# A change to a kernel

A Trainium2 kernel in Tile for eight cores. Each change is traced through the code before it is run; then its result is given, and at the end why.

## The inputs

From the reference program:

~~~python
kernel_name = 'mk_prb_d1_jaxref_r4_ecfbfb'
def setup_float32(seed: int=0):
    np.random.seed(seed)
    _w = jnp.asarray
    def _L0_attn_setup():
        import jax, jax.numpy as jnp
        import numpy as np
        DIM = 512
        HIDDEN = 704
        EPS = 1e-05
        key = jax.random.key(0)
        ks = jax.random.split(key, 8)
        B, T = (4, 512)
        x = jax.random.normal(ks[0], (B, T, DIM), dtype=jnp.float32)
        Wk = jax.random.normal(ks[1], (HIDDEN, DIM), dtype=jnp.float32) / np.sqrt(DIM)
        Wr = jax.random.normal(ks[2], (HIDDEN, DIM), dtype=jnp.float32) / np.sqrt(DIM)
        Wv = jax.random.normal(ks[3], (DIM, HIDDEN), dtype=jnp.float32) / np.sqrt(HIDDEN)
        time_mix_k = jnp.ones((DIM,), dtype=jnp.float32)
        time_mix_r = jnp.ones((DIM,), dtype=jnp.float32)
        time_decay = jax.random.uniform(ks[4], (HIDDEN,), dtype=jnp.float32, minval=-0.1, maxval=-0.01)
        ln_gamma = jnp.ones((DIM,), dtype=jnp.float32)
        ln_beta = jnp.zeros((DIM,), dtype=jnp.float32)
        return {'x': x, 'time_mix_k': time_mix_k, 'time_mix_r': time_mix_r, 'Wk': Wk, 'Wr': Wr, 'Wv': Wv, 'time_decay': time_decay, 'ln_gamma': ln_gamma, 'ln_beta': ln_beta}
    _L0_attn_in = _L0_attn_setup()
    def _L0_ffn_setup():
        import jax, jax.numpy as jnp
        import numpy as np
        key = jax.random.key(0)
        k1, k2, k3, k4, k5 = jax.random.split(key, 5)
        B, L, H, N = (2, 512, 512, 2048)
        x = jax.random.normal(k1, (B, L, H), dtype=jnp.float32)
        W0 = jax.random.normal(k2, (N, H), dtype=jnp.float32) * (1.0 / np.sqrt(H))
        bias0 = jax.random.normal(k3, (N,), dtype=jnp.float32) * 0.02
        W1 = jax.random.normal(k4, (H, N), dtype=jnp.float32) * (1.0 / np.sqrt(N))
        bias1 = jax.random.normal(k5, (H,), dtype=jnp.float32) * 0.02
        return {'x': x, 'W0': W0, 'bias0': bias0, 'W1': W1, 'bias1': bias1}
    _L0_ffn_in = _L0_ffn_setup()
    _d = {'L0_attn_x': _L0_attn_in['x'], 'L0_attn_time_mix_k': _L0_attn_in['time_mix_k'], 'L0_attn_time_mix_r': _L0_attn_in['time_mix_r'], 'L0_attn_Wk': _L0_attn_in['Wk'], 'L0_attn_Wr': _L0_attn_in['Wr'], 'L0_attn_Wv': _L0_attn_in['Wv'], 'L0_attn_time_decay': _L0_attn_in['time_decay'], 'L0_attn_ln_gamma': _L0_attn_in['ln_gamma'], 'L0_attn_ln_beta': _L0_attn_in['ln_beta'], 'L0_ffn_W0': _L0_ffn_in['W0'], 'L0_ffn_bias0': _L0_ffn_in['bias0'], 'L0_ffn_W1': _L0_ffn_in['W1'], 'L0_ffn_bias1': _L0_ffn_in['bias1']}
    _x0 = _d['L0_attn_x']
    _d['L0_attn_x'] = jax.random.normal(jax.random.fold_in(jax.random.key(0), 1), (4, 1024, 512), dtype=_x0.dtype)
    del _x0
    return _d
def setup_inputs():
    return {k: jnp.asarray(v).astype(jnp.bfloat16) for k, v in setup_float32(0).items()}
~~~

## The kernel

This version passes the check below.

~~~python
import math
from concourse import mybir
import concourse.bass as bass
from concourse.libnrt import (
    PhysicalAddress,
    get_dma_mask_from_physical,
    logical_to_physical_core_id,
)
F32 = mybir.dt.float32
BF = mybir.dt.bfloat16
AF = mybir.ActivationFunctionType
ALU = mybir.AluOpType
POOL = mybir.EngineType.Pool
SP = mybir.EngineType.SP
EPS = 1e-5
ARMS = 256
QUAD = ("core_b", "hbm")
def input_shard_spec():
    return {
        "L0_attn_x": (("core_a", "core_b"), "hbm", None),
        "L0_ffn_W0": (QUAD, None),
        "L0_ffn_bias0": (QUAD,),
        "L0_ffn_W1": (None, QUAD),
        "L0_attn_Wk": (None, QUAD),
        "L0_attn_Wr": (None, QUAD),
        "L0_attn_Wv": (QUAD, None),
    }
def route(arm, src_rank, dst_rank):
    base = arm.logical - arm.logical % 8
    dst = logical_to_physical_core_id(base + dst_rank, arm.node_id_4)
    src = logical_to_physical_core_id(base + src_rank, arm.node_id_4)
    pa = PhysicalAddress.from_phys(dst, node_id=arm.node_id_4)
    return dict(pid=pa.pnc, routing_id=pa.rid, dma_engine_mask=get_dma_mask_from_physical(src, dst))
def width(arm, src_rank, dst_rank):
    return bin(route(arm, src_rank, dst_rank)["dma_engine_mask"]).count("1")
def parts(arm, src_rank, dst_ranks, dsts, srcs, sems):
    ways = [route(arm, src_rank, d) for d in dst_ranks]
    mask = 0xFFFF
    for w in ways:
        mask &= w["dma_engine_mask"]
    bits = [b for b in range(16) if mask >> b & 1]
    n = len(ways)
    cut = [len(bits) * i // n for i in range(n + 1)]
    return [
        bass.RemoteDMATransfer(
            dma_engine_mask=sum(1 << b for b in bits[cut[i] : cut[i + 1]]),
            srcs=[srcs[i]],
            dsts=[bass.Dst(dsts[i], rid=w["routing_id"], pnc=w["pid"], write_sem=sems[i].sem)],
        )
        for i, w in enumerate(ways)
    ]
def kernel(tc, ins, outs):
    with tc.manual_schedule():
        body(tc, ins, outs)
def body(tc, ins, outs):
    nc = tc.nc
    out = outs[0]
    x = ins["L0_attn_x"]
    Wk, Wr, Wv = ins["L0_attn_Wk"], ins["L0_attn_Wr"], ins["L0_attn_Wv"]
    W0, W1 = ins["L0_ffn_W0"], ins["L0_ffn_W1"]
    o = out.rearrange("b t c -> (b t) c").rearrange("(r a p) c -> r p a c", r=8, p=128)
    G = [list(range(8))]
    HJ = [128] * 5 + [64]
    STORES = [(0, 0, 128, 0, 512, 2), (1, 0, 128, 0, 512, 2), (2, 0, 128, 0, 256, 1), (2, 0, 128, 256, 512, 1)]
    STORES += [(3, t, t + 64, c, c + 256, 1) for c in (0, 256) for t in (0, 64)]
    GRP = [[(0, 8)]] * 7 + [[(0, 4), (4, 8)]]
    V, S_, T, P = nc.vector, nc.scalar, nc.tensor, nc.gpsimd
    with (
        tc.sbuf_pool(name="sb", bufs=1) as sb,
        tc.sbuf_pool(name="wk", bufs=4) as wk,
        tc.psum_pool(name="pm", bufs=5) as pm,
        tc.psum_pool(name="pt", bufs=3) as pt,
    ):
        def new(shape, dt, name):
            return sb.tile(shape, dt, name=name)
        xt = new([128, 4, 512], BF, "xt")
        prm, b00 = new([128, 128], BF, "prm"), new([128, 4], F32, "b00")
        w0s = new([128, 4, 512], BF, "w0s")
        wks, wrs = new([128, 6, 128], BF, "wks"), new([128, 6, 128], BF, "wrs")
        w1s, wvs = new([128, 4, 512], BF, "w1s"), new([128, 768], BF, "wvs")
        bc = new([128, 3, 512], BF, "bc")
        idn, warm = new([128, 128], BF, "idn"), new([128, 512], BF, "warm")
        nhalf, zst = new([128, 4], F32, "nhalf"), new([128, 4], F32, "zst")
        sout, sin = [new([128, 4], F32, f"sout{g}") for g in range(2)], [new([128, 4], F32, f"sin{g}") for g in range(2)]
        mv, rs, sd, eps = new([128, 4, 2], F32, "mv"), new([128, 4], F32, "rs"), new([128, 4], F32, "sd"), new([128, 1], F32, "eps")
        xn = new([128, 4, 512], BF, "xn")
        pc, wd, ee = new([128, 32], F32, "pc"), new([128, 6], F32, "wd"), new([128, 6], F32, "ee")
        w0T = [new([128, 2052], BF, f"w0T{d}") for d in range(4)]
        w1T = [new([128, 2048], BF, f"w1T{d}") for d in range(4)]
        wkT, wrT, wvT = new([128, 2880], BF, "wkT"), new([128, 2880], BF, "wrT"), new([128, 3072], BF, "wvT")
        wko, wro, wvo = new([128, 704], BF, "wko"), new([128, 704], BF, "wro"), new([128, 768], BF, "wvo")
        xT, xs = new([128, 4, 512], BF, "xT"), new([128, 4, 512], BF, "xs")
        xk, xr = new([128, 4, 512], BF, "xk"), new([128, 4, 512], BF, "xr")
        edge, halo = new([128, 2, 4], BF, "edge"), new([128, 4], BF, "halo")
        land = new([128, 4, 8, 512], BF, "land")
        DT = new([128, 16, 512], BF, "DT")
        rk, S, rr, A = (new([128, 6, 512], BF, n) for n in ("rk", "S", "rr", "A"))
        bb, xb = new([128, 512], BF, "bb"), new([128, 4, 512], BF, "xb")
        xv = x[0].rearrange("(a p) c -> p a c", p=128)
        w0v = W0[:, :].rearrange("(a p) c -> p a c", p=128)
        for a in range(2):
            nc.sync.dma_start(out=xt[:, a, :], in_=xv[:, a, :])
        for n in range(4):
            nc.sync.dma_start(out=w0s[:, n, :], in_=w0v[:, n, :])
        for a in range(2, 4):
            nc.sync.dma_start(out=xt[:, a, :], in_=xv[:, a, :])
        V.memset(eps[:], EPS)
        V.memset(nhalf[:], -0.5)
        V.memset(warm[:], 0.0)
        tiny = wk.tile([128, 1], F32, name="tiny")
        S_.activation(tiny[:], eps[:], AF.Sqrt)
        P.memset(prm[:], 0.0)
        P.memset(idn[:], 0.0)
        P.affine_select(out=idn[:], in_=idn[:], pattern=[[-1, 128]], compare_op=ALU.not_equal, fill=1.0, base=0, channel_multiplier=1)
        P.memset(wvs[:, 704:768], 0.0)
        for t in (wks, wrs):
            P.memset(t[64:128, 5, :], 0.0)
        td = ins["L0_attn_time_decay"]
        def load_kr(s, w):
            nc.sync.dma_start(out=s[:, 0:5, :], in_=w[0:640, :].rearrange("(a p) c -> p a c", p=128))
            nc.sync.dma_start(out=s[0:64, 5, :], in_=w[640:704, :])
        nc.sync.dma_start(out=w0T[0][:, 2048:2052], in_=ins["L0_ffn_bias0"][:].rearrange("(a p) -> p a", p=128))
        load_kr(wks, Wk)
        load_kr(wrs, Wr)
        nc.sync.dma_start(out=prm[0:4, :], in_=ins["L0_attn_time_mix_k"][:].rearrange("(a p) -> a p", p=128))
        nc.sync.dma_start(out=prm[4:8, :], in_=ins["L0_attn_time_mix_r"][:].rearrange("(a p) -> a p", p=128))
        nc.sync.dma_start(out=prm[8:13, :], in_=td[0:640].rearrange("(a p) -> a p", p=128))
        nc.sync.dma_start(out=prm[13:14, 0:64], in_=td[640:704].rearrange("(a p) -> a p", p=64))
        nc.sync.dma_start(out=wvs[:, 0:704], in_=Wv[:, :])
        P.memset(zst[:], 0.0)
        for g in range(2):
            P.memset(sout[g][:], 0.0)
        P.memset(xs[:, :, 0:1], 0.0)
        P.memset(A[:, 5, :], 0.0)
        P.memset(ee[:], math.e)
        pw = pm.tile([128, 512], F32, name="mm")
        for _ in range(6):
            T.matmul(pw[:], lhsT=warm[:, 0:128], rhs=warm[:], start=True, stop=True)
        shared = [halo[:], land[:], wkT[:], wrT[:], wvT[:]] + [t[:] for t in sin + w0T[1:] + w1T[1:]]
        with tc.collective(replica_groups=G, shared_outs=shared, sems=9 + sum(q[1] > 1 for g in GRP for q in g)) as cc_:
            s_k, s_st0, s_st1, s_r, s_v, s_w1, s_loc, s_w0, s_w023 = cc_.sems[0:9]
            s_state = [s_st0, s_st1]
            free = list(cc_.sems[9:])
            s_out = [[free.pop() if q[1] > 1 else None for q in g] for g in GRP]
            def quad(r, d):
                return r - r % 4 + (r + d) % 4
            def spread(arm, dst, src, sem):
                r = arm.logical % 8
                ds = (1, 2, 3, 0)
                n = src.shape[1]
                cc_.remote_dma_fused(parts(arm, r, [quad(r, d) for d in ds], [dst[:, r % 4 * n : r % 4 * n + n]] * 4, [src[:]] * 4, [sem] * 4), local_sem=s_loc)
            def rotate(arm, tiles, d, sem):
                r = arm.logical % 8
                cc_.remote_dma(tiles[d][:], tiles[0][:], remote_sem=sem, local_sem=s_loc, **route(arm, r, quad(r, d)))
            sts = {}
            def stats(a):
                sts[a] = wk.tile([128, 6], F32, name="st")
                V.bn_stats(sts[a][:], xt[:, a, :])
            def aggr(a):
                V.bn_aggr(mv[:, a, :], sts[a][:])
            def std(a):
                S_.activation(sd[:, a : a + 1], mv[:, a, 1:2], AF.Sqrt, bias=eps[:])
            def rstd(a):
                V.reciprocal(rs[:, a : a + 1], sd[:, a : a + 1])
            def normalize(a):
                V.tensor_scalar(xn[:, a, :], xt[:, a, :], mv[:, a, 0:1], rs[:, a : a + 1], ALU.subtract, ALU.mult)
            def xn_transposes(pp, a):
                for c in range(4):
                    T.transpose(pp[:, c, :], xn[:, a, c * 128 : c * 128 + 128], idn[:])
            def kr_transposes(pp, s, js):
                for j in js:
                    T.transpose(pp[:, j * 128 : j * 128 + 128], s[:, j, :], idn[:])
            w0v = w0T[0][:, 0:2048].rearrange("p (n c k) -> p n c k", c=4, n=4)
            pw0 = []
            def w0_transposes(n):
                pw0.append(pt.tile([128, 4, 128], BF, name="pt"))
                for c in range(4):
                    T.transpose(pw0[n][:, c, :], w0s[:, n, c * 128 : c * 128 + 128], idn[:])
            def w0_copy(n):
                S_.copy(w0v[:, n, :, :], pw0[n][:])
            stats(0)
            aggr(0)
            std(0)
            stats(1)
            rstd(0)
            aggr(1)
            for n in range(3):
                w0_transposes(n)
            w0_copy(0)
            std(1)
            normalize(0)
            rstd(1)
            normalize(1)
            w0_copy(1)
            px = [pm.tile([128, 4, 128], BF, name="mm") for _ in range(2)]
            xn_transposes(px[0], 0)
            V.tensor_copy(xT[:, :, 0:128], px[0][:])
            w0_copy(2)
            w0_transposes(3)
            w0_copy(3)
            stats(2)
            aggr(2)
            xn_transposes(px[1], 1)
            S_.copy(xT[:, :, 128:256], px[1][:])
            for arm in tc.SwitchCoreId([POOL], n=ARMS):
                rotate(arm, w0T, 1, s_w0)
            std(2)
            stats(3)
            rstd(2)
            aggr(3)
            std(3)
            normalize(2)
            S_.copy(b00[:], w0T[0][:, 2048:2052])
            rstd(3)
            def gelu(d, i, p, b0):
                S_.activation(DT[:, d * 4 + i, :], p[:], AF.Gelu, bias=b0[:, i : i + 1])
            def ffn1_mm(d, i, p, h0, h1):
                for c in range(4):
                    T.matmul(p[:, h0:h1], lhsT=w0T[d][:, i * 512 + c * 128 : i * 512 + c * 128 + 128], rhs=xT[:, c, h0:h1], start=c == 0, stop=c == 3)
            def w1_transposes(h):
                pp = pt.tile([128, 1024], BF, name="pt")
                for i in range(2):
                    for c in range(4):
                        n = 2 * h + i
                        T.transpose(pp[:, i * 512 + c * 128 : i * 512 + c * 128 + 128], w1s[:, c, n * 128 : n * 128 + 128], idn[:])
                S_.copy(w1T[0][:, h * 1024 : h * 1024 + 1024], pp[:])
            ps = [pm.tile([128, 512], F32, name="mm") for _ in range(4)]
            def first(a, i):
                ffn1_mm(0, i, ps[i], a * 128, a * 128 + 128)
            for a in range(2):
                for i in range(4):
                    first(a, i)
            px2 = pm.tile([128, 4, 128], BF, name="mm")
            pk = pt.tile([128, 1024], BF, name="pt")
            kr_transposes(pk, wks, range(3))
            xn_transposes(px2, 2)
            kr_transposes(pk, wks, range(3, 6))
            normalize(3)
            V.tensor_copy(xT[:, :, 256:384], px2[:])
            V.tensor_copy(wko[:], pk[:, 0:704])
            pr = pt.tile([128, 1024], BF, name="pt")
            kr_transposes(pr, wrs, range(6))
            S_.copy(wro[:], pr[:, 0:704])
            px3 = pt.tile([128, 4, 128], BF, name="pt")
            first(2, 0)
            first(2, 1)
            xn_transposes(px3, 3)
            V.tensor_copy(xT[:, :, 384:512], px3[:])
            V.tensor_copy(edge[:, 1, :], xT[:, :, 1])
            V.tensor_copy(edge[:, 0, :], xT[:, :, 511])
            first(2, 2)
            first(2, 3)
            for i in range(4):
                first(3, i)
                gelu(0, i, ps[i], b00)
            pv = pt.tile([128, 1024], BF, name="pt")
            for j in range(6):
                T.transpose(pv[:, j * 128 : j * 128 + 128], wvs[:, j * 128 : j * 128 + 128], idn[:])
            T.transpose(pv[:, 768:896], prm[:], idn[:])
            V.tensor_copy(pc[:], pv[:, 768:800])
            S_.copy(wvo[:], pv[:, 0:768])
            for arm in tc.SwitchCoreId([POOL], n=ARMS):
                spread(arm, wkT, wko, s_k)
            P.memset(w1s[:, :, 0:1], 0.0)
            P.memset(bc[:, :, 0:1], 0.0)
            nc.sync.dma_start(out=w1s[:], in_=W1[:, :].rearrange("(a p) c -> p a c", p=128))
            for i, n in enumerate(("L0_attn_ln_gamma", "L0_attn_ln_beta", "L0_ffn_bias1")):
                nc.sync.dma_start(out=bc[:, i, :], in_=ins[n][:].rearrange("(o c) -> o c", o=1).to_broadcast([128, 512]))
            for arm in tc.SwitchCoreId([POOL], n=ARMS):
                r = arm.logical % 8
                if r % 2 == 0:
                    cc_.remote_dma_fused(parts(arm, r, [r + 1, r, r, r], [halo[:], halo[:], sin[0][:], sin[1][:]], [edge[:, 0, :], edge[:, 1, :], zst[:], zst[:]], [s_k, s_k, s_st0, s_st1]), local_sem=s_loc)
            cc_.wait_inc(s_w0, 16, acquire=[w0T[1][:]])
            cc_.wait_inc(s_k, 20, acquire=[wkT[:], halo[:]])
            P.tensor_tensor(out=wd[:], in0=ee[:], in1=pc[:, 8:14], op=ALU.pow)
            P.tensor_scalar(wd[:], wd[:], -1.0, None, ALU.mult)
            P.tensor_tensor(out=wd[:], in0=ee[:], in1=wd[:], op=ALU.pow)
            for arm in tc.SwitchCoreId([POOL], n=ARMS):
                spread(arm, wrT, wro, s_r)
                rotate(arm, w0T, 2, s_w023)
                rotate(arm, w0T, 3, s_w023)
                spread(arm, wvT, wvo, s_v)
            cc_.wait_inc(s_r, 16, acquire=[wrT[:]])
            cc_.wait_inc(s_w023, 32, acquire=[w0T[2][:], w0T[3][:]])
            def ffn1(d):
                b0 = wk.tile([128, 4], F32, name="b0")
                S_.copy(b0[:], w0T[d][:, 2048:2052])
                for i in range(4):
                    p = pm.tile([128, 512], F32, name="mm")
                    ffn1_mm(d, i, p, 0, 512)
                    gelu(d, i, p, b0)
            ffn1(1)
            w1_transposes(0)
            w1_transposes(1)
            def mix(t, off):
                for c in range(4):
                    V.scalar_tensor_tensor(out=t[:, c, :], in0=xs[:, c, :], scalar=pc[:, off + c : off + c + 1], in1=xT[:, c, :], op0=ALU.mult, op1=ALU.add)
            d0 = wk.tile([128, 4], F32, name="d0")
            def fix(t, off):
                d1 = wk.tile([128, 4], F32, name="d1")
                V.tensor_tensor(out=d1[:], in0=d0[:], in1=pc[:, off : off + 4], op=ALU.mult)
                V.tensor_tensor(out=t[:, :, 0], in0=d1[:], in1=xT[:, :, 0], op=ALU.add)
            for h in range(2):
                l, u = max(h * 256, 1), h * 256 + 256
                V.tensor_tensor(out=xs[:, :, l:u], in0=xT[:, :, l - 1 : u - 1], in1=xT[:, :, l:u], op=ALU.subtract)
            mix(xk, 0)
            V.tensor_tensor(out=d0[:], in0=halo[:], in1=xT[:, :, 0], op=ALU.subtract)
            fix(xk, 0)
            mix(xr, 4)
            fix(xr, 4)
            def kr_mm(p, w, j, n, src, c):
                T.matmul(p, lhsT=w[:, c * 704 + j * 128 : c * 704 + j * 128 + n], rhs=src[:, c, :], start=c == 0, stop=c == 3)
            def project(w, src, fin):
                for j in range(5):
                    p = pm.tile([128, 512], F32, name="mm")
                    for c in range(4):
                        kr_mm(p[:], w, j, 128, src, c)
                    fin(j, p)
            project(wkT, xk, lambda j, p: S_.activation(rk[:, j, :], p[:], AF.Relu))
            p = pm.tile([128, 512], F32, name="mm")
            for c in range(4):
                kr_mm(p[0:64], wkT, 5, 64, xk, c)
                kr_mm(p[64:128], wrT, 5, 64, xr, c)
            S_.activation(rk[0:64, 5, :], p[0:64], AF.Relu)
            S_.copy(rr[0:64, 5, :], p[64:128])
            for g in range(2):
                cc_.wait_inc(s_state[g], 4, acquire=[sin[g][:]])
                for j in range(3 * g, 3 * g + 3):
                    hj = HJ[j]
                    V.tensor_tensor_scan(S[0:hj, j, :], wd[0:hj, j : j + 1].to_broadcast([hj, 512]), rk[0:hj, j, :], sin[g][0:hj, j - 3 * g : j - 3 * g + 1], ALU.mult, ALU.add)
                if g == 0:
                    V.tensor_copy(sout[g][:, 0:3], S[:, 0:3, 511])
                else:
                    V.tensor_copy(sout[g][:, 0:2], S[:, 3:5, 511])
                    V.tensor_copy(sout[g][0:64, 2:3], S[0:64, 5:6, 511])
                for arm in tc.SwitchCoreId([POOL], n=ARMS):
                    r = arm.logical % 8
                    if r % 2 == 0:
                        cc_.remote_dma_fused(parts(arm, r, [r + 1] * 4, [sin[g][:]] * 4, [sout[g][:]] * 4, [s_state[g]] * 4)[:1], local_sem=s_loc)
            for arm in tc.SwitchCoreId([POOL], n=ARMS):
                for d in range(1, 4):
                    rotate(arm, w1T, d, s_w1)
            project(wrT, xr, lambda j, p: S_.copy(rr[:, j, :], p[:]))
            for j, hj in enumerate(HJ):
                V.tensor_tensor(out=A[0:hj, j, :], in0=S[0:hj, j, :], in1=rr[0:hj, j, :], op=ALU.mult)
            P.tensor_tensor(out=bb[:], in0=bc[:, 1, :], in1=bc[:, 2, :], op=ALU.add)
            for a in range(4):
                P.tensor_tensor(out=xb[:, a, :], in0=xt[:, a, :], in1=bb[:], op=ALU.add)
            ffn1(2)
            ffn1(3)
            cc_.wait_inc(s_v, 16, acquire=[wvT[:]])
            cc_.wait_inc(s_w1, 48, acquire=[t[:] for t in w1T[1:]])
            wv4 = wvT[:].rearrange("p (a c) -> p a c", a=4)
            zs = {}
            def att(a):
                p = pt.tile([128, 4, 128], F32, name="pt")
                for j in range(6):
                    T.matmul(p[:], lhsT=A[:, j, a * 128 : a * 128 + 128], rhs=wv4[:, :, j * 128 : j * 128 + 128], start=j == 0, stop=j == 5)
                pf = p[:].rearrange("p a c -> p (a c)")
                st = wk.tile([128, 6], F32, name="st")
                m2 = wk.tile([128, 2], F32, name="m2")
                ve = wk.tile([128, 1], F32, name="ve")
                rs2 = wk.tile([128, 1], F32, name="rs2")
                V.bn_stats(st[:], pf)
                V.bn_aggr(m2[:], st[:])
                V.tensor_scalar(ve[:], m2[:, 1:2], EPS, None, ALU.add)
                P.tensor_tensor(out=rs2[:], in0=ve[:], in1=nhalf[:, 0:1], op=ALU.pow)
                def rest():
                    z = wk.tile([128, 512], BF, name="z")
                    V.tensor_scalar(z[:], pf, m2[:, 0:1], rs2[:], ALU.subtract, ALU.mult)
                    V.tensor_tensor(out=z[:], in0=z[:], in1=bc[:, 0, :], op=ALU.mult)
                    V.tensor_tensor(out=z[:], in0=z[:], in1=xb[:, a, :], op=ALU.add)
                    zs[a] = z
                return rest
            def ffn2(a, t0, t1, c0, c1):
                p = pm.tile([128, 512], F32, name="mm")
                m = (t1 - t0) * (c1 - c0) // 128
                parts = [(o, c0 + o // 64 * m) for o in range(0, 128, t1 - t0)]
                for n in range(16):
                    for o, c in parts:
                        T.matmul(p[o : o + t1 - t0, 0:m], lhsT=DT[:, n, a * 128 + t0 : a * 128 + t1], rhs=w1T[n // 4][:, n % 4 * 512 + c : n % 4 * 512 + c + m], start=n == 0, stop=n == 15)
                for o, c in parts:
                    V.tensor_tensor(out=land[t0:t1, a, 0, c : c + m], in0=p[o : o + t1 - t0, 0:m], in1=zs[a][t0:t1, c : c + m], op=ALU.add)
                return land[t0:t1, a, 0, c0:c1]
            def output(k, then=None):
                a, t0, t1, c0, c1, n = STORES[k]
                w = (c1 - c0) // n
                u0, u1 = (48 if t0 else 0), (48 if t1 < 128 else 128)
                for i in range(n):
                    e0, e1 = c0 + i * w, c0 + i * w + w
                    y = ffn2(a, t0, t1, e0, e1)
                    if i == 0 and then:
                        then()
                    end = i == n - 1
                    for arm in tc.SwitchCoreId([POOL, SP] if end else [POOL], n=ARMS):
                        r = arm.logical % 8
                        if r:
                            sem = s_out[k][[q0 <= r < q1 for q0, q1 in GRP[k]].index(True)]
                            cc_.remote_dma(land[t0:t1, a, r, e0:e1], y, remote_sem=sem, local_sem=s_loc, **route(arm, r, 0))
                        elif end:
                            for g, (q0, q1) in enumerate(GRP[k]):
                                if q1 > 1:
                                    cc_.wait_inc(s_out[k][g], n * sum(width(arm, q, 0) for q in range(q0, q1) if q), acquire=[land[t0:t1, a, max(q0, 1) : q1, c0:c1]])
                                nc.sync.dma_start(out=o[q0:q1, u0:u1, a, c0:c1].rearrange("r p c -> p r c"), in_=land[u0:u1, a, q0:q1, c0:c1])
                        if end and k == len(STORES) - 1:
                            sent = sum(c[-1] for c in STORES) * width(arm, r, 0) if r else 0
                            cc_.wait_inc(s_loc, (144 if r % 2 else 168) + sent, block_collective=True)
            rest = att(0)
            then = att(1)
            rest()
            for k in range(len(STORES)):
                output(k, then)
                then = att(k + 2) if k < 2 else None
~~~

## The check

Each version is built for the chip and then run in the instruction-level simulator with its race detector on. The run must end, and the outputs must be finite and agree with the reference within bounds. A version can fail by a data race, a semaphore race, a deadlock, NaN or inf, wrong values, a read of memory that it has not written, or a refusal by the build. The simulator fills memory that was never written with NaN and refuses most reads of bytes that still belong to an earlier tile. Tile gives a tile its slot at its first write; tiles of one tag take their slots in the order in which the code first writes them, while other ready work may be reordered; a deadlock over slots is found when the kernel is built. The race detector takes semaphore waits and drains, with what follows from them, as order. Queue order serves between TensorE's matmuls and transposes, except in the row-tile case below; on another engine it does not order a compute instruction's write after an earlier compute instruction's read, whatever the distance. It also counts as data races, when nothing orders them, two engines on one PSUM bank and 32-partition quadrant, reads included; two matmuls from different row tiles of one tiling mode into one bank and quadrant; and two Pool instructions in which different Q7 cores both read or both write the same 16 partitions, the cores being counted from each operand's start partition. A wait on an engine's compute instruction covers its earlier compute instructions. Most reads of SBUF or PSUM bytes last written under another tensor's name are refused, padding included.

## Change 1, to the kernel above

~~~diff
--- before.py
+++ after.py
@@ -63,7 +63,7 @@
     HJ = [128] * 5 + [64]
     STORES = [(0, 0, 128, 0, 512, 2), (1, 0, 128, 0, 512, 2), (2, 0, 128, 0, 256, 1), (2, 0, 128, 256, 512, 1)]
     STORES += [(3, t, t + 64, c, c + 256, 1) for c in (0, 256) for t in (0, 64)]
-    GRP = [[(0, 8)]] * 7 + [[(0, 4), (4, 8)]]
+    GRP = [[(0, 8)]] * 2 + [[(0, 4), (4, 8)]] * 2 + [[(0, 8)]] * 3 + [[(0, 4), (4, 8)]]
     V, S_, T, P = nc.vector, nc.scalar, nc.tensor, nc.gpsimd
     with (
         tc.sbuf_pool(name="sb", bufs=1) as sb,
@@ -77,7 +77,7 @@
         prm, b00 = new([128, 128], BF, "prm"), new([128, 4], F32, "b00")
         w0s = new([128, 4, 512], BF, "w0s")
         wks, wrs = new([128, 6, 128], BF, "wks"), new([128, 6, 128], BF, "wrs")
-        w1s, wvs = new([128, 4, 512], BF, "w1s"), new([128, 768], BF, "wvs")
+        w1s, wvs = new([128, 16, 128], BF, "w1s"), new([128, 768], BF, "wvs")
         bc = new([128, 3, 512], BF, "bc")
         idn, warm = new([128, 128], BF, "idn"), new([128, 512], BF, "warm")
         nhalf, zst = new([128, 4], F32, "nhalf"), new([128, 4], F32, "zst")
@@ -97,11 +97,11 @@
         rk, S, rr, A = (new([128, 6, 512], BF, n) for n in ("rk", "S", "rr", "A"))
         bb, xb = new([128, 512], BF, "bb"), new([128, 4, 512], BF, "xb")
         xv = x[0].rearrange("(a p) c -> p a c", p=128)
-        w0v = W0[:, :].rearrange("(a p) c -> p a c", p=128)
+        w0v = W0[:, :].rearrange("(p a) c -> a p c", a=4)
         for a in range(2):
             nc.sync.dma_start(out=xt[:, a, :], in_=xv[:, a, :])
         for n in range(4):
-            nc.sync.dma_start(out=w0s[:, n, :], in_=w0v[:, n, :])
+            nc.sync.dma_start(out=w0s[:, n, :], in_=w0v[n])
         for a in range(2, 4):
             nc.sync.dma_start(out=xt[:, a, :], in_=xv[:, a, :])
         V.memset(eps[:], EPS)
@@ -119,7 +119,7 @@
         def load_kr(s, w):
             nc.sync.dma_start(out=s[:, 0:5, :], in_=w[0:640, :].rearrange("(a p) c -> p a c", p=128))
             nc.sync.dma_start(out=s[0:64, 5, :], in_=w[640:704, :])
-        nc.sync.dma_start(out=w0T[0][:, 2048:2052], in_=ins["L0_ffn_bias0"][:].rearrange("(a p) -> p a", p=128))
+        nc.sync.dma_start(out=w0T[0][:, 2048:2052], in_=ins["L0_ffn_bias0"][:].rearrange("(p a) -> p a", a=4))
         load_kr(wks, Wk)
         load_kr(wrs, Wr)
         nc.sync.dma_start(out=prm[0:4, :], in_=ins["L0_attn_time_mix_k"][:].rearrange("(a p) -> a p", p=128))
@@ -217,13 +217,6 @@
             def ffn1_mm(d, i, p, h0, h1):
                 for c in range(4):
                     T.matmul(p[:, h0:h1], lhsT=w0T[d][:, i * 512 + c * 128 : i * 512 + c * 128 + 128], rhs=xT[:, c, h0:h1], start=c == 0, stop=c == 3)
-            def w1_transposes(h):
-                pp = pt.tile([128, 1024], BF, name="pt")
-                for i in range(2):
-                    for c in range(4):
-                        n = 2 * h + i
-                        T.transpose(pp[:, i * 512 + c * 128 : i * 512 + c * 128 + 128], w1s[:, c, n * 128 : n * 128 + 128], idn[:])
-                S_.copy(w1T[0][:, h * 1024 : h * 1024 + 1024], pp[:])
             ps = [pm.tile([128, 512], F32, name="mm") for _ in range(4)]
             def first(a, i):
                 ffn1_mm(0, i, ps[i], a * 128, a * 128 + 128)
@@ -257,13 +250,17 @@
             for j in range(6):
                 T.transpose(pv[:, j * 128 : j * 128 + 128], wvs[:, j * 128 : j * 128 + 128], idn[:])
             T.transpose(pv[:, 768:896], prm[:], idn[:])
+            for h in range(2):
+                l, u = max(h * 256, 1), h * 256 + 256
+                V.tensor_tensor(out=xs[:, :, l:u], in0=xT[:, :, l - 1 : u - 1], in1=xT[:, :, l:u], op=ALU.subtract)
             V.tensor_copy(pc[:], pv[:, 768:800])
             S_.copy(wvo[:], pv[:, 0:768])
             for arm in tc.SwitchCoreId([POOL], n=ARMS):
                 spread(arm, wkT, wko, s_k)
             P.memset(w1s[:, :, 0:1], 0.0)
             P.memset(bc[:, :, 0:1], 0.0)
-            nc.sync.dma_start(out=w1s[:], in_=W1[:, :].rearrange("(a p) c -> p a c", p=128))
+            for g in range(4):
+                nc.sync.dma_start(out=w1s[32 * g : 32 * g + 32], in_=W1[:, g * 128 : g * 128 + 128].rearrange("(b j) k -> j b k", j=32))
             for i, n in enumerate(("L0_attn_ln_gamma", "L0_attn_ln_beta", "L0_ffn_bias1")):
                 nc.sync.dma_start(out=bc[:, i, :], in_=ins[n][:].rearrange("(o c) -> o c", o=1).to_broadcast([128, 512]))
             for arm in tc.SwitchCoreId([POOL], n=ARMS):
@@ -290,8 +287,6 @@
                     ffn1_mm(d, i, p, 0, 512)
                     gelu(d, i, p, b0)
             ffn1(1)
-            w1_transposes(0)
-            w1_transposes(1)
             def mix(t, off):
                 for c in range(4):
                     V.scalar_tensor_tensor(out=t[:, c, :], in0=xs[:, c, :], scalar=pc[:, off + c : off + c + 1], in1=xT[:, c, :], op0=ALU.mult, op1=ALU.add)
@@ -300,12 +295,10 @@
                 d1 = wk.tile([128, 4], F32, name="d1")
                 V.tensor_tensor(out=d1[:], in0=d0[:], in1=pc[:, off : off + 4], op=ALU.mult)
                 V.tensor_tensor(out=t[:, :, 0], in0=d1[:], in1=xT[:, :, 0], op=ALU.add)
-            for h in range(2):
-                l, u = max(h * 256, 1), h * 256 + 256
-                V.tensor_tensor(out=xs[:, :, l:u], in0=xT[:, :, l - 1 : u - 1], in1=xT[:, :, l:u], op=ALU.subtract)
             mix(xk, 0)
             V.tensor_tensor(out=d0[:], in0=halo[:], in1=xT[:, :, 0], op=ALU.subtract)
             fix(xk, 0)
+            V.transpose(out=w1T[0][:].rearrange("p (a b j) -> p b a j", a=4, b=16), in_=w1s[:].rearrange("p b (i a) -> p b a i", a=4))
             mix(xr, 4)
             fix(xr, 4)
             def kr_mm(p, w, j, n, src, c):
~~~

### Trace

1. The hunks in order.
- GRP: stores 2 and 3 get two rank groups. Touches `s_out`, the collective's semaphore count, output waits and DMAs.
- `w1s`: from [128, 4, 512] to [128, 16, 128].
- `w0v` and its DMA: hidden row of `w0s[p, n]` becomes 4p+n.
- bias0 DMA into `w0T[0][:, 2048:2052]`: index 4p+a.
- `w1_transposes` removed: two "pt" tiles, 32 TensorE transposes, two ScalarE copies into `w1T[0]`.
- The `xs` subtraction loop moves up, ahead of the `pc` copy.
- W1 DMA becomes four DMAs, 32 partitions each.
- The two `w1_transposes` calls go; a `V.transpose` from `w1s` to `w1T[0]` arrives after `fix(xk, 0)`.

2. GRP. The list has 2+2+3+1 = 8 entries for 8 STORES, so k=2, 3 and 7 hold `[(0, 4), (4, 8)]`. The semaphore count is 9 plus 5 single entries plus 3 pairs = 20, and `free` holds 11, popped 11 times. Is any index out of range? No: all q1 exceed 1. The total of 20 is below the 256 hardware semaphores on the core, of which some are reserved.

3. Do the waits count the right increments? For k=2, n=1. Rank 2 picks group 0, rank 5 group 1. Rank 0 waits for the widths of ranks 1 to 3 on the first semaphore with `acquire=land[0:128, 2, 1:4, 0:256]`, then of ranks 4 to 7 on the second with slice 4:8. Each sender sends once, so each total can be reached only when all its senders have finished. The first store reads slots 0:4: slot 0 is `y`, written locally by VectorE, and 1:4 are acquired. The second reads 4:8. `u0,u1` = 0,128. For k=3 the columns 256:512 behave alike. Senders await nothing from these waits, so no cycle forms. `sent` sums the n field (10 in total) by width and does not depend on the groups. Closed.

4. W0. `W0` local is [512, 512]; `"(p a) c -> a p c"` with a=4 gives [4, 128, 512], and `w0v[n]` is [128, 512], matching `w0s[:, n, :]`. The later TensorE transposes put in `w0T[0]` block n, column k, hidden unit 4k+n. So `DT[p, d*4+i, :]` is hidden 4p+i of the shard that `w0T[d]` came from. The bias DMA gives `[p, a]` = bias0[4p+a], and `gelu` uses column i: the same unit. The rotated copies carry weight and bias in one tile, so every core uses the same permutation. What remains is that W1 must use it too.

5. W1 load. For g, the source `W1[:, g*128 : g*128+128]` is [512, 128], rearranged with j=32 to [32, 16, 128]; the destination `w1s[32g:32g+32]` has that shape. Thus w1s[32g+j, b, k] = W1[32b+j, 128g+k]. g=0 covers partitions 0–31, g=3 covers 96–127, and all 16x128 columns are written. The source inner run is 128 contiguous elements, and partition steps appear only in dim 0. The preceding `P.memset(w1s[:, :, 0:1], 0.0)` now writes [128, 16, 1]; the DMAs overwrite those bytes, and Tile tracks that write-after-write. Sync's DMAs wait for Pool, which has no dependence on the later transpose. No fault.

6. The VectorE transpose. The Trainium skill, on the vector engine, says that its transpose works on independent 32x32 blocks, SBUF to SBUF. Input view: `"p b (i a) -> p b a i"`, a=4, shape [128, 16, 4, 32], element w1s[p, b, 4i+a]. Output view of `w1T[0]`: `"p (a b j) -> p b a j"`, shape [128, 16, 4, 32], column 512a+32b+j. Each run of 32 free elements is one block. Block (b, a), partition group g: out[32g+i, b, a, j] = in[32g+j, b, a, i] = W1[32b+j, 128g+4i+a].
- First, g=0,b=0,a=0: w1T[0][i, j] = W1[j, 4i]; partition i should hold hidden 4i. Right.
- Middle, g=1,b=7,a=2,i=5,j=3: partition 37, column 1024+224+3 = 1251, value W1[227, 150]; 4·37+2 = 150 and output column 227. Right.
- Last, g=3,b=15,a=3,i=31,j=31: partition 127, column 2047, W1[511, 511]; 4·127+3 = 511. Right.
`ffn2` multiplies `DT[:, n, ...]` by `w1T[n // 4][:, n % 4 * 512 + c ...]`, whose unit is 4p+n%4. This meets step 4 exactly.

7. Is the operand legal? Both are bf16 in SBUF, starting at partition 0, with one partition dim and three free dims; steps are 128,1,4 in and 32,512,1 out. Partition and three free dims fit the 4-D pattern that the Trainium skill describes for SBUF operands. One tensor input means no quadrant mismatch. The skill does not say whether the transpose's builder accepts strided three-dim free patterns; that is a residual risk.

8. Readers of `w1T[0]`. `rotate(arm, w1T, d, s_w1)` and `ffn2` come later in the code and depend on the one VectorE write, which fills all 2048 columns. `w1T[0]` is not in `shared`, so no peer writes it. Does the transpose block VectorE forever? It waits for four W1 DMAs, released by Pool's memset after `spread(arm, wkT, wko, s_k)`; `wko` was copied earlier. `halo`, needed earlier on VectorE, has the same upstream. No cycle.

9. Moved `xs`. At that point `xT` columns 0:128, 256:384 and 384:512 came from VectorE, 128:256 from ScalarE. h=0 reads 0:256 and writes 1:256; h=1 reads 255:512 and writes 256:512. Column 0 is Pool's memset. `mix` still comes after. Reading ScalarE's piece is a tracked dependency. The `pc` and `wvo` reads of `pv` share a bank as before, but Tile's bank tracking serializes them, and the move alters only when they happen.

10. Removed transposes. Two "pt" tiles vanish, so after `pv` the next "pt" is in `att(0)`; with three slots, fewer claims cannot add a wait. "mm" claims are unchanged. `w1s` has the same bytes: 16·128 = 4·512. The `xs` and `w0v` names have no stale use: the second `w0v` is assigned after the loads.

11. Weighing. The riskiest new access is `V.transpose` into `w1T[0]`; its index algebra closes against W0's 4p+n order and all its bytes are written first by the four DMAs. Left open is only the builder's acceptance of the strided views. The forecast is that the version passes.

Verdict before the run: it passes the check (chance of passing: 83 in 100).

### Result

The version passed the check.

## Why change 1 passed

A near version read memory that it had not written, or went out of bounds:

~~~text
concourse.bass_interp.WorkerFailure: Worker process crashed during simulation: 1 (exit code 1), 8 (exit code 1)
Worker 1 raised RuntimeError: Attempt to read data for sbuf tensor pc_130 (id: 28) accessed memory that's uninitialized
(The other workers' errors are in this exception's `raised`, and on stderr.)
~~~

From that version to this one:

~~~diff
--- before.py
+++ after.py
@@ -251,4 +251,8 @@
                 T.transpose(pv[:, j * 128 : j * 128 + 128], wvs[:, j * 128 : j * 128 + 128], idn[:])
             T.transpose(pv[:, 768:896], prm[:], idn[:])
+            for h in range(2):
+                l, u = max(h * 256, 1), h * 256 + 256
+                V.tensor_tensor(out=xs[:, :, l:u], in0=xT[:, :, l - 1 : u - 1], in1=xT[:, :, l:u], op=ALU.subtract)
+            V.tensor_copy(pc[:], pv[:, 768:800])
             S_.copy(wvo[:], pv[:, 0:768])
             for arm in tc.SwitchCoreId([POOL], n=ARMS):
@@ -292,8 +296,4 @@
                 V.tensor_tensor(out=d1[:], in0=d0[:], in1=pc[:, off : off + 4], op=ALU.mult)
                 V.tensor_tensor(out=t[:, :, 0], in0=d1[:], in1=xT[:, :, 0], op=ALU.add)
-            for h in range(2):
-                l, u = max(h * 256, 1), h * 256 + 256
-                V.tensor_tensor(out=xs[:, :, l:u], in0=xT[:, :, l - 1 : u - 1], in1=xT[:, :, l:u], op=ALU.subtract)
-            V.tensor_copy(pc[:], pv[:, 768:800])
             mix(xk, 0)
             V.tensor_tensor(out=d0[:], in0=halo[:], in1=xT[:, :, 0], op=ALU.subtract)
~~~

The place that could most easily break in the change is the new layout of hidden units. `W0[:, :].rearrange("(p a) c -> a p c", a=4)` and the bias rearrangement put unit 4p+i in partition p of `DT[:, d * 4 + i, :]`. `ffn2` is right only if `w1T[0]` uses the same order. `w1s[32 * g : 32 * g + 32]` filled from `"(b j) k -> j b k"`, then `V.transpose` on 32x32 blocks with `"p b (i a) -> p b a i"`, gives partition 32g+i, column 512a+32b+j the value W1[32b+j, 128g+4i+a], which is unit 4p+a. The block behaviour is a skill-page rule; the rest is the code.

The near version's run shows the other place. There `V.tensor_copy(pc[:], pv[:, 768:800])` stood after `ffn1(1)`, next to `mix`. Pool reads `pc[:, 8:14]` earlier in the code, for `wd`, so that read came before any write, and the message names `pc_130` as uninitialized. In this version the copy stands after the `prm` transpose and the moved `xs` loop, before that Pool read, so Tile records the read as following the write. The moved `xs` loop reads only `xT`, complete by then.

On a chip. No chip run of this version is shown, and a pass in the simulator leaves that open.

The trace in hindsight. Step 6 decided it: its three samples recompute correctly and meet step 4's unit 4p+n. Step 9 is sound on `xs`, but treats the `pc` copy only as a bank matter and never names Pool's `pc[:, 8:14]` read, the one the near version broke. Step 1 is false in "32 TensorE transposes": each `w1_transposes` call made 2·4 = 8, so the two calls made 16; nothing later in the trace rests on that number. The result settles step 7's doubt: the build accepts the strided views.

To carry over. When a change permutes a contracted index in one operand, compute the index held by each partition in both operands. When it moves a copy, find every engine's first read of its destination in code order.
